# A change to a kernel

A Trainium2 kernel in raw Bass. Each change is traced through the code before it is run; then its result is given, and at the end why.

## The inputs

The reference program's inputs, by name, type and shape:

~~~text
L0_attn_a_x: float32 [2, 2048, 256]
L0_attn_a_Wq: float32 [256, 1024]
L0_attn_a_Wk: float32 [256, 1024]
L0_attn_a_Wv: float32 [256, 1024]
L0_attn_a_Wo: float32 [1024, 256]
L0_attn_a_bo: float32 [256]
L0_attn_b_W_q: float32 [256, 256]
L0_attn_b_W_k: float32 [256, 256]
L0_attn_b_W_v: float32 [256, 256]
L0_attn_b_W_o: float32 [256, 256]
L0_attn_b_log_c: float32 []
L0_attn_b_beta: float32 []
L0_attn_b_attention_bias: float32 []
L0_ffn_W_lin: float32 [256, 256]
L0_ffn_b_lin: float32 [256]
L0_ffn_gate_w: float32 [8, 256]
L0_ffn_left: float32 [8, 256, 4]
L0_ffn_right: float32 [8, 4, 256]
~~~

## The kernel

This version passes the check below. Parts that the changes do not touch are left out, as marked.

~~~python
from contextlib import ExitStack
import concourse.bass as bass
from concourse import mybir
F32 = mybir.dt.float32
F32R = mybir.dt.float32r
BF16 = mybir.dt.bfloat16
U32 = mybir.dt.uint32
ALU = mybir.AluOpType
ACT = mybir.ActivationFunctionType
AX = mybir.AxisListType
P = 128
BATCH, SEQ, D = 2, 2048, 256
TB = SEQ // P
NT = BATCH * TB
KC = D // P
LN_EPS = 1e-5
BANK = 512
# ... lines 18 to 52 left out
def stage_ln_stats(nc, env, name):
    with ExitStack() as ctx:
# ... lines 55 to 57 left out
        step = env.ctx.enter_context(nc.semaphore(f"{name}_step"))
# ... lines 59 to 86 left out
E, R = 8, 4
NB_OUT = D + E + E * R
def stage_ffn(nc, env, name, w_cat, right_aug, out=None):
# ... lines 90 to 92 left out
    with ExitStack() as ctx:
        def sb(n, shape, dt=F32):
            return ctx.enter_context(nc.sbuf_tensor(f"{name}_{n}", shape, dt))
        def sem(n):
            return env.ctx.enter_context(nc.semaphore(f"{name}_{n}"))
# ... lines 98 to 103 left out
        prob, rest, hit, first, second = (sb(n, [P, NT, E]) for n in ("prob", "rest", "hit", "first", "second"))
# ... lines 105 to 110 left out
        step, shifted, exp_done, tl_done = sem("step"), sem("shifted"), sem("exp_done"), sem("tl_done")
# ... lines 112 to 152 left out
        def _(dve):
            def normalize(t, j, first_quad=False):
                if not first_quad:
                    dve.wait_ge(xT_done, t - 3)
                nc.vector.tensor_scalar(xn[:, j, :], tiles_of_X(t), env.mean[:, bass.ds(t, 1)],
                                        env.rstd[:, bass.ds(t, 1)], ALU.subtract, ALU.mult).then_inc(xn_done, 1)
            def base(t, j, first_quad, last_quad):
# ... lines 160 to 162 left out
                nc.vector.tensor_tensor(tiles_of_X(t), ps_joint(j, 0, D), tiles_of_X(t), ALU.add).then_inc(base_added, 1)
# ... lines 164 to 169 left out
            def then(ins):
                done[0] += 1
                ins.then_inc(step, 1)
                dve.wait_ge(step, done[0])
# ... lines 174 to 180 left out
            nc.vector.tensor_tensor(prob[:, :, :], logits, of_row(0), ALU.subtract).then_inc(shifted, 1)
# ... lines 182 to 212 left out
        def _(act):
            nc.scalar.preload_act_table_set("exp_and_others")
            def transposed(t, j, first_quad=False):
# ... lines 216 to 218 left out
                nc.scalar.activation(xnT[:, j, :], ps_xT(j), ACT.Copy).then_inc(xT_copied, 1)
            def raws(t, j, first_quad, last_quad):
                act.wait_ge(joint_done, t + 1)
                nc.scalar.activation(raw[:, bass.ds(t, 1), :].rearrange("p a n -> p (a n)"), ps_joint(j, D, NB_OUT),
                                     ACT.Copy).then_inc(raw_copied, 1)
# ... lines 224 to 230 left out
            def left(q0, first_pair):
                for j in range(2):
# ... lines 233 to 235 left out
                    nc.scalar.activation(tlT[:, j, :], ps_tlT(j), ACT.Copy).then_inc(tlT_copied, 1)
# ... lines 237 to 288 left out
def stage_attn_a(nc, env, wqk, wv, wo, bo, slopes):
# ... lines 290 to 300 left out
    NV, NQK = 4, 16
# ... lines 302 to 310 left out
    with ExitStack() as ctx:
        def sb(n, shape, dt=F32):
            return ctx.enter_context(nc.sbuf_tensor(f"a_{n}", shape, dt))
        def sem(n):
            return env.ctx.enter_context(nc.semaphore(f"a_{n}"))
# ... lines 316 to 343 left out
        scores_done, max_done, nmax_done = sem("scores_done"), sem("max_done"), sem("nmax_done")
        exp_done, zinv_done, zrep_done = sem("exp_done"), sem("zinv_done"), sem("zrep_done")
        probT_done, act_evac, dve_evac = sem("probT_done"), sem("act_evac"), sem("dve_evac")
        zT_done, zT_copied, av_done, oT_done = sem("zT_done"), sem("zT_copied"), sem("av_done"), sem("oT_done")
        op_done, x_added = sem("op_done"), sem("x_added")
        passed = sem("passed")
        block = ctx.enter_context(nc.Block())
        PT_BANKS = (4, 5, 7)
        def bank(i, a=0, b=BANK):
            return env.psum[:, i * BANK + a:i * BANK + b]
        def ps_scores(c, width):
            return env.psum[:, (c % 2) * 2 * BANK:(c % 2) * 2 * BANK + width]
        def evacuate(eng, copy, u, g, dve_side):
            h, it = u % 2, u // 2
            il = it % 2
            for i, (a, z) in enumerate(evacs[u]):
# ... lines 360 to 362 left out
                eng.wait_ge(probT_done, g * NEV + e + 1)
                if it % 2 == 0 and i == 0 or (it % 2 == 0 and count(on_dve, e) == count(on_dve, evac0[u]) and dve_side):
                    if it >= 2:
                        eng.wait_ge(av_done, g * NIB + it // 2)
                    else:
                        eng.wait_ge(av_done, g * NIB)
                src = bank(PT_BANKS[e % 3], 0, (z - a) * P).rearrange("p (j i) -> p j i", i=P)
                copy(pT[:, h, a:z, il * P:(il + 1) * P], src).then_inc(dve_evac if dve_side else act_evac, 1)
        @block.sync
        def _(sp):
            sp.dma_start(bo_sb[:, :], bo.to_broadcast([P, D])).then_inc(consts, 16)
            sp.dma_start(slope_sb[:, :], slopes.to_broadcast([P, HA])).then_inc(consts, 16)
            with sp.Fori(0, BATCH) as b:
                with sp.Fori(0, PAIRS) as hp:
# ... lines 377 to 383 left out
                    sp.dma_start(wv_sb[:, :, :], wv[bass.ds(hp, 1)].rearrange("a p c d -> p (a c) d")).then_inc(w_loaded, 16)
                    sp.wait_ge(op_done, g * NIB)
                    sp.dma_start(wo_sb[:, :], wo[bass.ds(hp, 1)].rearrange("a p d -> p (a d)")).then_inc(wo_loaded, 16)
# ... lines 387 to 395 left out
        def _(dve):
            dve.wait_ge(consts, 32)
            dve.wait_ge(iota_done, 1)
            with dve.Fori(0, BATCH) as b:
                with dve.Fori(0, TB // 4) as quad:
                    for j in range(4):
# ... lines 402 to 404 left out
                        nc.vector.tensor_scalar(xn[:, j, :], xt, env.mean[:, bass.ds(t, 1)],
                                                env.rstd[:, bass.ds(t, 1)], ALU.subtract, ALU.mult).then_inc(xn_done, 1)
# ... lines 407 to 411 left out
                with dve.Fori(0, PAIRS) as hp:
# ... lines 413 to 418 left out
                    for v in range(NQK):
                        blk, h, t = v // 4, v // 2 % 2, v % 2
                        cols = slice(blk * BANK, (blk + 1) * BANK)
                        ps = bank((NV + v) % 4)
                        dve.wait_ge(hi_done, g * NQK + v + 1)
                        if t == 0:
                            nc.vector.tensor_tensor(q_st[DH:P, h, cols], ps[DH:P, :], q_st[DH:P, h, cols].bitcast(F32),
                                                    ALU.subtract).then_inc(lo_done, 1)
                        else:
                            nc.vector.tensor_tensor(k_lo[:, h, cols], ps, k_hi[:, h, cols].bitcast(F32),
                                                    ALU.subtract).then_inc(lo_done, 1)
                    dve.wait_ge(bias_done, (g + 1) * 2)
                    for s in range(STEPS):
                        u = s
                        if u < UNITS:
# ... lines 434 to 438 left out
                            for i, (a, z) in enumerate(chunks[u]):
                                dve.wait_ge(scores_done, g * NCH + chunk0[u] + i + 1)
                                dve.sem_inc(passed, 1)
# ... lines 442 to 462 left out
                        for ib in range(NIB):
                            if av_step[ib] + 1 == s:
                                dve.wait_ge(av_done, g * NIB + ib + 1)
# ... lines 466 to 472 left out
                            if op_step[ib] + 1 == s:
# ... lines 474 to 476 left out
                                nc.vector.tensor_tensor(xt, bank(6), xt, ALU.add).then_inc(x_added, 1)
# ... lines 478 to 481 left out
        def _(act):
            nc.scalar.preload_act_table_set("exp_and_others")
            with act.Fori(0, BATCH) as b:
# ... lines 485 to 490 left out
                with act.Fori(0, PAIRS) as hp:
                    g = b * PAIRS + hp
                    act.wait_ge(av_done, g * NIB)
                    for v in range(NV):
                        act.wait_ge(proj_done, g * NPROJ + v + 1)
                        nc.scalar.activation(v_sb[:, 4 * v:4 * v + 4, :],
                                             bank(v).rearrange("p (t d) -> p t d", t=4), ACT.Copy).then_inc(v_copied, 1)
                    act.wait_ge(scores_done, g * NCH)
# ... lines 499 to 504 left out
                    for s in range(STEPS):
# ... lines 506 to 512 left out
                        for ib in range(NIB):
                            if av_step[ib] == s:
                                act.wait_ge(av_done, g * NIB + ib + 1)
                                act.wait_ge(oT_done, g * NIB + ib)
                                nc.scalar.activation(zT[:, :], bank(6, IB, BANK), ACT.Copy).then_inc(zT_copied, 1)
# ... lines 518 to 520 left out
        def _(pe):
            pe.wait_ge(mask_done, 2)
            with pe.Fori(0, BATCH) as b:
# ... lines 524 to 532 left out
                pe.sem_inc(passed, 1)
                with pe.Fori(0, PAIRS) as hp:
# ... lines 535 to 557 left out
                    def scores(u):
                        it, h = u // 2, u % 2
                        rows = slice(it * P, (it + 1) * P)
                        for i, (a, z) in enumerate(chunks[u]):
# ... lines 562 to 574 left out
                            last.then_inc(scores_done, 1)
# ... lines 576 to 592 left out
                    def product_with_v(ib):
# ... lines 594 to 609 left out
                        last.then_inc(av_done, 1)
# ... lines 611 to 629 left out
HB, DB = 16, 16
GUARD = 1e-5
FLOOR = 1e-12
AUG = DB + 2
SPLITS = 7
Q_PARTS = {"h": (0, 7, 3), "m": (1, 5, 3), "l": (2, 6, 3)}
K_PARTS = {"h": (3, 6, 1), "m": (0, 2, 1), "l": (2, 7, 4)}
KST = SPLITS * AUG
COLS = SEQ
NCHK = TB
# ... lines 640 to 647 stand in the diff
    n = len(slots)
    return [next(d for d in range(1, n + 1) if slots[(i - d) % n] == slots[i]) for i in range(n)]
A_BACK, Y_BACK = reuse(A_SLOTS), reuse(Y_SLOTS)
MAX_SHIFT = 80.0
MAX_DIST = 14.4
def stage_attn_b(nc, env, w_qkv, w_o, scalars, ra_scratch, x_scratch, kv_scratch):
    with ExitStack() as ctx:
        def sb(n, shape, dt=F32):
            return ctx.enter_context(nc.sbuf_tensor(f"b_{n}", shape, dt))
        def sem(n):
# ... lines 658 to 664 stand in the diff
        sq = tiles[:, 6, 0:2 * 3 * D].rearrange("p (j n) -> p j n", j=2)
        osq = tiles[:, 10:12, :].rearrange("p a n -> p (a n)")
        oT = tiles[:, 12, 0:2 * D].rearrange("p (j n) -> p j n", j=2)
        wo_sb = tiles[:, 13, 0:KC * D].rearrange("p (c n) -> p c n", c=KC)
        ra_rep = sb("ra_rep", [P, 2, SEQ])
        qT = sb("qT", [KST, 2, SEQ], BF16)
        kT = sb("kT", [KST, 2, SEQ], BF16)
# ... lines 672 to 677 stand in the diff
        zinv = sb("zinv", [P, TB])
        sc = sb("sc", [P, 24])
        NS_Q, E_K, EN_K, CAP_K = range(4)
        tmp = tiles[:, 6, :].rearrange("p (i n) -> p i n", n=TB * HB)
        nsq = tiles[:, 7, 0:3 * TB * HB].rearrange("p (i n) -> p i n", n=TB * HB)
        ons = tiles[:, 8, 0:3 * TB * HB].rearrange("p (i n) -> p i n", n=TB * HB)
        raT = tiles[:, 9, 0:2 * P].rearrange("p (c k) -> p c k", c=2)
# ... lines 685 to 691 stand in the diff
        S = {n: sem(n) for n in names}
        block = ctx.enter_context(nc.Block())
        def bank(i, a=0, b=BANK):
            return env.psum[:, i * BANK + a:i * BANK + b]
        def half_ps(j):
            return env.psum[:, j * 2 * BANK:(j + 1) * 2 * BANK]
        (LOGC, BETA, C, SC, NEG_S, SHIFT, XMAX, ONE, MINUS1, C2, NEG_C) = range(11)
        def col(i, n=1):
# ... lines 700 to 714 stand in the diff
            if SQUARES[k] != name:
                return
            eng.wait_ge(S["a_ready"], g * NCHK + k + 1)
# ... lines 718 to 735 stand in the diff
            def sync():
# ... lines 737 to 785 stand in the diff
            with sp.Fori(0, BATCH) as b:
                sp.wait_ge(S["x_added"], b * TB)
                sp.dma_start(w_in, w_qkv.rearrange("(c p) n -> p c n", p=P)).then_inc(S["w_loaded"], 16)
                xs = x_scratch.rearrange("(t p) d -> p t d", p=P)
                for q in range(4):
                    ts = slice(q * NT // 4, (q + 1) * NT // 4)
                    sp.dma_start(xs[:, ts, :], env.X[:, ts, :]).then_inc(S["x_saved"], 16)
                sp.wait_ge(S["raT_copied"], b + 1)
# ... lines 794 to 835 stand in the diff
                for q in range(4):
                    ts = slice(q * NT // 4, (q + 1) * NT // 4)
                    sp.dma_start(env.X[:, ts, :], xs[:, ts, :]).then_inc(S["x_back"], 16)
                sp.wait_ge(S["x_back"], (b + 1) * 64)
                sp.sem_inc(S["passed"], 1)
        @block.gpsimd
        def _(pool):
            count = [0]
            nc.gpsimd.memset(v_aug[:, :, :, :], 0.0).then_inc(S["zeroed"], 1)
            pool.wait_ge(S["zeroed"], 1)
            nc.gpsimd.memset(v_aug[:, :, :, DB:DB + 1], 1.0).then_inc(S["zeroed"], 1)
            pool.wait_ge(S["zeroed"], 2)
            with pool.Fori(0, BATCH) as b:
                pool.wait_ge(S["v_ready"], b + 1)
# ... lines 850 to 862 stand in the diff
            def link(ins):
                n_chain[0] += 1
                ins.then_inc(S["chain"], 1)
# ... lines 866 to 901 left out
            base = [None, 0]
            def chained(ins):
# ... lines 904 to 911 stand in the diff
                def normalize(t):
                    if t >= 4:
                        dve.wait_ge(S["xT_done"], b * TB + t - 3)
# ... lines 915 to 924 stand in the diff
                        normalize(t)
                    if t % 4 == 3 and t >= 7:
# ... lines 927 to 936 left out
                chained(nc.vector.tensor_tensor(n2, n2, nsq[:, 0:2, :], ALU.mult))
                nc.vector.tensor_copy(arr[:, NS_Q, :], n2[:, 0, :])
                chained(nc.vector.tensor_scalar(x2, n2, col(NEG_C), 1.0, ALU.mult, ALU.add))
                chained(nc.vector.tensor_scalar(x2, x2, FLOOR, None, ALU.max))
                nc.vector.tensor_scalar(arr[:, CAP_K, :], x2[:, 1, :], 1.0 / GUARD, None, ALU.mult)
                chained(nc.vector.reciprocal(tmp[:, 7, :], x2[:, 1, :]))
                nc.vector.reciprocal(ons[:, 2, :], x2[:, 0, :]).then_inc(S["ra_done"], 1)
                chained(nc.vector.tensor_scalar(arr[:, E_K, :], tmp[:, 7, :], col(C2), None, ALU.mult))
                nc.vector.tensor_tensor(arr[:, EN_K, :], n2[:, 1, :], arr[:, E_K, :], ALU.mult)
                chained(nc.vector.tensor_tensor(f2[:, 1, :], f2[:, 1, :], arr[:, E_K, :], ALU.mult))
                chained(nc.vector.tensor_scalar(f2[:, 1, :], f2[:, 1, :], -2.0, None, ALU.mult))
# ... lines 948 to 960 stand in the diff
                    if back < 8 and (k >= back or not first):
                        dve.wait_ge(*summed(g, k - back))
                    for s in range(2):
                        dve.wait_ge(S["scores_done"], g * 2 * NCHK + 2 * k + s + 1)
                        nc.vector.scalar_tensor_tensor(out=a[:, s * HALF:(s + 1) * HALF],
                                                       in0=ra_rep[:, j, s * HALF:(s + 1) * HALF], scalar=cap[:, j, k:k + 1],
                                                       in1=half_ps(s), op0=ALU.min, op1=ALU.mult).then_inc(S["scores_read"], 1)
                def clamp(g, k, j):
                    a = a_slot(k, j)
                    dve.wait_ge(S["scores_read"], g * 2 * NCHK + 2 * k + 2)
                    nc.vector.tensor_scalar(a, a, 1.0, 1.0 + GUARD, ALU.add, ALU.max).then_inc(S["a_ready"], 1)
                def group_copied(g, i, j):
                    dve.wait_ge(S["grpT_done"], g * 4 + i + 1)
                    dst = (qT, kT)[i // 2][:, j, (i % 2) * 1024:(i % 2 + 1) * 1024]
                    nc.vector.tensor_copy(dst, bank(6 + (i + 1) % 2).bitcast(BF16)[0:KST, :]).then_inc(S["grp_copied"], 1)
                def out_copy(g):
                    dve.wait_ge(S["av_done"], av((g + 1) * NCHK))
                    dve.wait_ge(S["oT_done"], g)
                    nc.vector.tensor_copy(o_sb[:, :], out_bank(g_par)).then_inc(S["o_copied"], 1)
                def out_scale(g, h):
                    dve.wait_ge(S["oT_done"], g + 1)
                    o = bank(6).rearrange("p (c i d) -> p i c d", c=4, i=4)
                    z = zinv[:, :].rearrange("p (i c) -> p i c", c=4)
# ... lines 984 to 990 stand in the diff
                def out_bank(par):
                    return bank(4 + par)
# ... lines 993 to 995 left out
                def head(h, j, first, last):
                    nonlocal g_par
                    g = b * HB + h
                    dve.wait_ge(S[f"ra_loaded{j}"], (g - j) * 8 + 16)
                    dve.wait_ge(S["pool_step"], (g + 1) * PREP)
                    for k in range(NCHK):
                        argument(g, k, j, first)
                        if k:
                            square_by(dve, nc.vector, "D", g, k - 1, j)
                        clamp(g, k, j)
                        if not last and 8 <= k < 12:
                            group_copied(g + 1, k - 8, 1 - j)
                        if not first and k == 12:
                            g_par = 1 - j
                            out_copy(g - 1)
                        if not first and k == 14:
                            out_scale(g - 1, h - 1)
                    square_by(dve, nc.vector, "D", g, NCHK - 1, j)
                g_par = 0
                dve.wait_ge(S["x_saved"], (b + 1) * 64)
                dve.wait_ge(S["kv_saved"], (b + 1) * 32)
                head(0, 0, True, False)
                with dve.Fori(0, HB // 2 - 1) as i:
                    head(i * 2 + 1, 1, False, False)
                    head(i * 2 + 2, 0, False, False)
                head(HB - 1, 1, False, True)
                g = b * HB + HB
                g_par = 1
# ... lines 1024 to 1030 stand in the diff
                nc.vector.reduce_sum(ons[:, 0, :], osq.rearrange("p (n d) -> p n d", d=DB), AX.X).then_inc(S["osum_done"], 1)
                dve.wait_ge(S["oroot_done"], b + 1)
# ... lines 1033 to 1041 stand in the diff
                    xt = env.X[:, bass.ds(b * TB + t, 1), :].rearrange("p a d -> p (a d)")
                    nc.vector.tensor_tensor(xt, bank(2 + t % 2, 0, D), xt, ALU.add).then_inc(S["x_added"], 1)
                while base[1] < FACTORS:
                    chained(nc.vector.tensor_copy(col(T + 10), col(ONE)))
                assert base[1] == FACTORS, base[1]
                dve.wait_ge(S["x_added"], (b + 1) * TB)
        @block.scalar
        def _(act):
# ... lines 1050 to 1058 left out
            with act.Fori(0, BATCH) as b:
                act.wait_ge(S["x_added"], b * TB)
                for q in range(TB // 4 + 1):
                    if q < TB // 4:
                        act.wait_ge(S["xT_done"], b * TB + 4 * q + 4)
                        for c in range(KC):
                            nc.scalar.activation(xnT[:, c, q * BANK:(q + 1) * BANK], bank(4 + c), ACT.Copy
                                                 ).then_inc(S["xT_copied"], 1)
                    for t in range(max(4 * q - 4, 0), 4 * q):
                        act.wait_ge(S["proj_done"], b * TB + t + 1)
                        ps = half_ps(t % 2)[:, 0:3 * D]
# ... lines 1070 to 1077 stand in the diff
                nc.scalar.activation(tmp[:, 3:5, :], tmp[:, 0:2, :], ACT.Tanh).then_inc(S["th_all"], 1)
                act.wait_ge(S["raT_done"], b + 1)
# ... lines 1080 to 1107 stand in the diff
                            roots(g, n + 1, j)
                        elif not last:
                            roots(g + 1, 0, 1 - j)
                        weights(g, n, j)
                NB = NCHK // BATCHED
                act.wait_ge(S["x_saved"], (b + 1) * 64)
                act.wait_ge(S["kv_saved"], (b + 1) * 32)
                roots(b * HB, 0, 0)
                act_head(b * HB, 0, False)
                with act.Fori(0, HB // 2 - 1) as i:
# ... lines 1118 to 1122 left out
                nc.scalar.activation(ons[:, 1, :], ons[:, 0, :], ACT.Sqrt).then_inc(S["oroot_done"], 1)
                for t in range(TB):
# ... lines 1125 to 1127 left out
                    nc.scalar.activation(oT[:, t % 2, :], bank(t % 2, 0, D), ACT.Copy).then_inc(S["loT_copied"], 1)
        @block.tensor
        def _(pe):
            pe.sem_inc(S["av_done"], AHEAD)
            with pe.Fori(0, BATCH) as b:
                for q in range(TB // 4 + 1):
# ... lines 1134 to 1143 left out
                    for t in range(4 * q - 4, 4 * q):
                        if t >= 2:
                            pe.wait_ge(S["tok_copied"], b * TB + t - 1)
# ... lines 1147 to 1155 left out
                pe.wait_ge(S["tok_copied"], (b + 1) * TB)
                pe.wait_ge(S["raT_copied"], b + 1)
                def group(g, i, j):
                    if i == 0:
                        pe.wait_ge(S["stack_done"], g + 1)
                    pe.wait_ge(S["grp_copied"], g * 4 + max(i - 1, 0))
                    ps = bank(6 + (i + 1) % 2).bitcast(BF16)
                    for t in range(8):
                        src = stack[:, i // 2, (i % 2) * 8 + t, :, :].rearrange("p s d -> p (s d)")
                        last = nc.tensor.transpose(ps[0:KST, t * P:(t + 1) * P], src, env.ident_bf[:, :])
                    last.then_inc(S["grpT_done"], 1)
                def scores(g, k, j, first):
                    for s in range(2):
                        n = g * 2 * NCHK + 2 * k + s
                        if first and k == 0:
                            pe.wait_ge(S["scores_read"], g * 2 * NCHK)
                        elif k > 0:
                            pe.wait_ge(S["scores_read"], n - 1)
                        else:
                            pe.wait_ge(S["scores_read"], g * 2 * NCHK - (1 - s))
                        for i in range(2):
                            cs = slice(s * HALF + i * BANK, s * HALF + (i + 1) * BANK)
# ... lines 1178 to 1187 stand in the diff
                                                y_slot(k, j)[:, i * BANK:(i + 1) * BANK],
                                                start=(k == 0), stop=(k == NCHK - 1), skip_group_check=True)
                    last.then_inc(S["av_done"], 1)
                def out_transposes(g, grouped):
                    pe.wait_ge(S["o_copied"], g + 1)
                    pe.wait_ge(S["grp_copied"], grouped)
                    for c in range(4):
                        last = nc.tensor.transpose(bank(6, c * P, (c + 1) * P), o_sb[:, c * P:(c + 1) * P], env.ident[:, :])
                    last.then_inc(S["oT_done"], 1)
# ... lines 1197 to 1210 stand in the diff
                            if k == 9:
                                pe.wait_ge(S["o_done"], g * 4 - 4 if not first else g * 4)
                                pe.wait_ge(S["scores_read"], g * 2 * NCHK)
                            group(g + 1, k - 8, 1 - j)
                        if not first and k == 13:
                            out_transposes(g - 1, (g + 2) * 4 if not last else (g + 1) * 4)
# ... lines 1217 to 1227 stand in the diff
                out_transposes(g - 1, g * 4)
                pe.wait_ge(S["o_scaled"], b + 1)
                pe.wait_ge(S["wo_loaded"], (b + 1) * 16)
                def transpose_out(t):
# ... lines 1232 to 1238 stand in the diff
                for t in range(TB):
                    if t + 1 < TB:
                        transpose_out(t + 1)
# ... lines 1242 to 1244 left out
                    for c in range(KC):
                        last = nc.tensor.matmul(bank(2 + t % 2, 0, D), oT[:, t % 2, c * P:(c + 1) * P], wo_sb[:, c, :],
# ... lines 1247 to 1249 left out
def program(nc, x, wqk, wv, wo, bo, slopes, w_cat, right_aug, w_qkv, w_o, scalars, out):
    ra_scratch = nc.dram_tensor("ra_scratch", (BATCH, TB * HB, P), F32).ap()
    x_scratch = nc.dram_tensor("x_scratch", (BATCH * SEQ, D), F32).ap()
    kv_scratch = nc.dram_tensor("kv_scratch", (BATCH, 2, P, TB * D), F32).ap()
# ... lines 1254 to 1295 left out
~~~

## The check

Each version is built for the chip and then run in the instruction-level simulator with its race detector on. The run must end, and the outputs must be finite and agree with the reference within bounds. A version can fail by a data race, a semaphore race, a deadlock, NaN or inf, wrong values, a read of memory that it has not written, or a refusal by the build. The simulator fills memory that was never written with NaN and refuses most reads of bytes that still belong to an earlier tile.

## Change 1, to the kernel above

~~~diff
--- before.py
+++ after.py
@@ -640,8 +640,9 @@
 HALF = COLS // 2
 BATCHED = 4
 SQUARES = "DDPD" * 4
-A_SLOTS = [6, 7, 8, 9, 14, 2] * 2 + [6, 7, 8, 9, 14] * 4
-Y_SLOTS = [10, 11, 12, 13, 15, 16, 17, 18, 3, 4, 5] * 2 + [10, 11, 12, 13, 15, 16, 17, 18, 3, 4]
+A_SLOTS = [6, 7, 8, 9, 14, 2, 5] * 2 + [6, 7, 8, 9, 14, 2] * 3
+Y_PAIRS = [3, 10, 12, 15, 3, 17, 10, 12, 3, 15, 17, 10, 3, 12, 15, 17]
+Y_SLOTS = [s + i for s in Y_PAIRS for i in range(2)]
 AHEAD = 16
 V_LAG = 10
 def reuse(slots):
@@ -658,7 +659,8 @@
             return env.ctx.enter_context(nc.semaphore(f"b_{n}"))
         tiles = sb("tiles", [P, 15, COLS])
         x_ring = env.X[:, :, :].rearrange("p t d -> p (t d)").rearrange("p (s n) -> p s n", n=COLS)
-        tok = tiles[:, 0:6, :].rearrange("p s n -> p (s n)").rearrange("p (a t d) -> p a t d", a=3, d=D)
+        tok = tiles[:, 0:6, :].rearrange("p s n -> p (s n)").rearrange("p (a h t d) -> p a h t d", a=3, h=HB, d=DB)
+        out_tok = tiles[:, 2:4, :].rearrange("p s n -> p (s n)").rearrange("p (t d) -> p t d", d=D)
         xnT = tiles[:, 10:10 + KC, :]
         xn = tiles[:, 12, :].rearrange("p (j d) -> p j d", d=D)[:, 0:4, :]
         w_in = tiles[:, 13, 0:KC * 3 * D].rearrange("p (c n) -> p c n", c=KC)
@@ -672,6 +674,8 @@
         v_aug = sb("v_aug", [P, 2, TB, 32])
         cap = sb("cap", [P, 2, TB])
         aug = sb("aug", [P, 2, TB, AUG])
+        k_raw = sb("k_raw", [P, TB * DB])
+        v_raw = sb("v_raw", [P, TB * DB])
         stack = sb("stack", [P, 2, TB, SPLITS, AUG], BF16)
         arr = sb("arr", [P, 4, TB * HB])
         o_sb = sb("o_sb", [P, BANK])
@@ -685,7 +689,7 @@
         names = ("scal_loaded scal chain w_loaded wo_loaded zeroed xn_done xT_done xT_copied proj_done tok_copied "
                  "sq_done nsq_done root_all x_all th_all ra_done raT_done raT_copied ra_stored ra_loaded0 ra_loaded1 "
                  "pool_step stack_done grpT_done grp_copied "
-                 "x_saved x_back tok_done kv_saved k_loaded v_loaded0 v_loaded1 v_ready scores_done scores_read a_ready sq_D sq_P "
+                 "x_saved x_back tok_done kv_saved k_loaded v_loaded v_ready scores_done scores_read a_ready sq_D sq_P "
                  "root_done sum0 sum1 sum2 sum3 sum4 sum5 sum6 sum7 ln_done w_done av_done "
                  "o_copied oT_done o_done osq_done osum_done oroot_done o_scaled loT_done loT_copied out_done "
                  "x_added gz_done arr_freed passed").split()
@@ -700,15 +704,18 @@
             return sc[:, i:i + n]
         def a_slot(k, j):
             return tiles[:, A_SLOTS[j * NCHK + k], :]
-        def y_slot(k, j):
+        def y_slot(k, j, n=1):
             s = Y_SLOTS[j * NCHK + k]
-            return tiles[:, s, :] if s < 15 else x_ring[:, s - 15, :]
+            slots = tiles[:, s:s + n, :] if s < 15 else x_ring[:, s - 15:s - 15 + n, :]
+            return slots.rearrange("p s n -> p (s n)")
         def av(n):
             return n + AHEAD
         def y_free(g, k, j):
             return av(g * NCHK + k + 1 - Y_BACK[j * NCHK + k])
         def summed(g, k):
             return S[f"sum{k % 8}"], (g * (NCHK // 8) + k // 8 + 1) * 16
+        def pairs_to(g, k):
+            return g * (NCHK // 2) + k // 2 + 1
         def squared(g, k):
             return g * SQUARES.count(SQUARES[k]) + SQUARES[:k].count(SQUARES[k])
         def square_by(eng, engine, name, g, k, j):
@@ -718,18 +725,18 @@
             eng.wait_ge(S["av_done"], y_free(g, k, j))
             a = a_slot(k, j)
             engine.tensor_tensor(y_slot(k, j), a, a, ALU.mult).then_inc(S["sq_" + name], 1)
-        PREP = 16
+        PREP = 17
         def squares(eng, engine, g, n, j):
             for k in range(n * BATCHED, (n + 1) * BATCHED):
                 square_by(eng, engine, "P", g, k, j)
         def sums(eng, engine, g, n, j):
             for k in range(n * BATCHED, (n + 1) * BATCHED):
-                eng.wait_ge(S["root_done"], g * NCHK + k + 1)
+                eng.wait_ge(S["root_done"], pairs_to(g, k))
                 eng.sem_inc(S["passed"], 1)
                 engine.dma_start(y_slot(k, j), a_slot(k, j), accum_op=ALU.add).then_inc(S[f"sum{k % 8}"], 16)
-        def prep(eng, engine, b, h, j, alone):
+        def prepare(eng, engine, b, h, j, part, alone=False):
             g = b * HB + h
-            n = [0]
+            n = [(0, 6, 10)[part]]
             def step(ins):
                 n[0] += 1
                 ins.then_inc(S["pool_step"], 1)
@@ -737,49 +744,63 @@
                 eng.wait_ge(S["pool_step"], g * PREP + n[0])
                 eng.sem_inc(S["passed"], 1)
             def of(i):
-                return arr[:, i, :].rearrange("p (t h) -> p t h", h=HB)[:, :, bass.ds(h, 1)]
-            def toks(i):
-                return tok[:, i, :, :].rearrange("p t (h d) -> p t h d", d=DB)[:, :, bass.ds(h, 1), :].rearrange(
-                    "p t a d -> p t (a d)")
-            if not alone:
-                squares(eng, engine, g - 1, 0, 1 - j)
-            if not (isinstance(h, int) and h < 2):
-                eng.wait_ge(S["scores_read"], (g - 1) * 2 * NCHK)
-                eng.sem_inc(S["passed"], 1)
-            step(engine.tensor_copy(cap[:, j, :].unsqueeze(2), of(CAP_K)))
-            step(engine.tensor_copy(aug[:, 0, :, 0:DB], toks(0)))
-            step(engine.tensor_copy(aug[:, 0, :, DB:DB + 1], of(NS_Q)))
-            step(engine.memset(aug[:, 0, :, DB + 1:AUG], 1.0))
-            step(engine.tensor_copy(aug[:, 1, :, DB:DB + 1], of(E_K)))
-            step(engine.tensor_copy(aug[:, 1, :, DB + 1:AUG], of(EN_K)))
-            if alone:
-                engine.tensor_copy(aug[:, 1, :, 0:DB], toks(1)).then_inc(S["k_loaded"], 16)
-            eng.wait_ge(S["k_loaded"], (g + 1) * 16)
-            sync()
-            eng.wait_ge(S["grpT_done"], g * 4)
-            eng.sem_inc(S["passed"], 1)
-            for part in "hml":
+                return arr[:, i, bass.ds(h * TB, TB)].unsqueeze(2)
+            def rows(i):
+                return tok[:, i, bass.ds(h, 1), :, :].rearrange("p a t d -> p (a t) d")
+            def split(p):
                 for i, places in enumerate((Q_PARTS, K_PARTS)):
-                    a, z, d = places[part]
+                    a, z, d = places[p]
                     dst = stack[:, i, :, a:z:d, :]
                     step(engine.tensor_copy(dst, aug[:, i, :, :].unsqueeze(2).to_broadcast(list(dst.shape))))
-                if part == "l":
-                    break
+            def rest(p):
+                for i, places in enumerate((Q_PARTS, K_PARTS)):
+                    step(engine.tensor_tensor(aug[:, i, :, :], aug[:, i, :, :], stack[:, i, :, places[p][0], :],
+                                              ALU.subtract))
+            if part == 0:
+                step(engine.tensor_copy(aug[:, 0, :, 0:DB], rows(0)))
+                step(engine.tensor_copy(aug[:, 0, :, DB:DB + 1], of(NS_Q)))
+                step(engine.memset(aug[:, 0, :, DB + 1:AUG], 1.0))
+                step(engine.tensor_copy(aug[:, 1, :, DB:DB + 1], of(E_K)))
+                step(engine.tensor_copy(aug[:, 1, :, DB + 1:AUG], of(EN_K)))
+                if alone:
+                    k = rows(1)
+                else:
+                    eng.wait_ge(S["k_loaded"], (b * (HB - 1) + h) * 16)
+                    eng.sem_inc(S["passed"], 1)
+                    k = k_raw[:, :].rearrange("p (t d) -> p t d", d=DB)
+                step(engine.tensor_copy(aug[:, 1, :, 0:DB], k))
                 sync()
-                for i, places in enumerate((Q_PARTS, K_PARTS)):
-                    step(engine.tensor_tensor(aug[:, i, :, :], aug[:, i, :, :], stack[:, i, :, places[part][0], :],
-                                              ALU.subtract))
+            elif part == 1:
+                eng.wait_ge(S["grpT_done"], g * 4)
+                eng.sem_inc(S["passed"], 1)
+                split("h")
                 sync()
-            sync()
-            assert n[0] == PREP, n[0]
-            eng.sem_inc(S["stack_done"], 1)
+                rest("h")
+                sync()
+            else:
+                if not (isinstance(h, int) and h < 2):
+                    eng.wait_ge(S["scores_read"], (g - 1) * 2 * NCHK)
+                    eng.sem_inc(S["passed"], 1)
+                step(engine.tensor_copy(cap[:, j, :].unsqueeze(2), of(CAP_K)))
+                split("m")
+                sync()
+                rest("m")
+                sync()
+                split("l")
+                sync()
+                eng.sem_inc(S["stack_done"], 1)
+            assert n[0] == (6, 10, 17)[part], n[0]
+        def take_v(eng, engine, b, h, j, alone=False):
+            g = b * HB + h
             if alone:
-                engine.tensor_copy(v_aug[:, j, :, 0:DB], toks(2)).then_inc(S["v_ready"], 1)
-                return
-            for i in range(NCHK // BATCHED):
-                if i:
-                    squares(eng, engine, g - 1, i, 1 - j)
-                sums(eng, engine, g - 1, i, 1 - j)
+                v = tok[:, 2, bass.ds(h, 1), :, :].rearrange("p a t d -> p (a t) d")
+            else:
+                eng.wait_ge(S["av_done"], av((g - 1) * NCHK))
+                eng.sem_inc(S["passed"], 1)
+                eng.wait_ge(S["v_loaded"], (b * (HB - 1) + h) * 16)
+                eng.sem_inc(S["passed"], 1)
+                v = v_raw[:, :].rearrange("p (t d) -> p t d", d=DB)
+            engine.tensor_copy(v_aug[:, j, :, 0:DB], v).then_inc(S["v_ready"], 1)
         @block.sync
         def _(sp):
             sp.dma_start(sc[:, LOGC:BETA + 1], scalars.to_broadcast([P, 2])).then_inc(S["scal_loaded"], 16)
@@ -794,42 +815,37 @@
                 sp.dma_start(ra_scratch[bass.ds(b, 1)].rearrange("a (c p) k -> p (a c) k", p=P), raT
                              ).then_inc(S["ra_stored"], 16)
                 sp.wait_ge(S["ra_stored"], (b + 1) * 16)
-                kv = kv_scratch[bass.ds(b, 1)].rearrange("b a p (t d) -> p (b a) t d", d=D)
+                kv = kv_scratch[bass.ds(b, 1)].rearrange("b a p (h n) -> p (b a) h n", h=HB)
                 sp.wait_ge(S["tok_done"], b + 1)
                 for i in range(2):
-                    sp.dma_start(kv[:, i, :, :], tok[:, 1 + i, :, :]).then_inc(S["kv_saved"], 16)
+                    sp.dma_start(kv[:, i, :, :], tok[:, 1 + i, :, :, :].rearrange("p h t d -> p h (t d)")
+                                 ).then_inc(S["kv_saved"], 16)
                 sp.wait_ge(S["kv_saved"], (b + 1) * 32)
                 def of_head(i, h):
-                    return kv[:, i, :, :].rearrange("p t (h d) -> p t h d", d=DB)[:, :, bass.ds(h, 1), :].rearrange(
-                        "p t a d -> p t (a d)")
+                    return kv[:, i, bass.ds(h, 1), :].rearrange("p a n -> p (a n)")
                 def load_k(h):
-                    g = b * HB + h
-                    sp.wait_ge(S["pool_step"], g * PREP)
-                    sp.dma_start(aug[:, 1, :, 0:DB], of_head(0, h)).then_inc(S["k_loaded"], 16)
-                def load_v(h, j):
-                    g = b * HB + h
-                    sp.wait_ge(S["av_done"], av((g - 1) * NCHK))
-                    sp.dma_start(v_aug[:, j, :, 0:DB], of_head(1, h)).then_inc(S[f"v_loaded{j}"], 16)
+                    sp.wait_ge(S["pool_step"], (b * HB + h - 1) * PREP + 6)
+                    sp.dma_start(k_raw[:, :], of_head(0, h)).then_inc(S["k_loaded"], 16)
+                def load_v(h):
+                    sp.wait_ge(S["v_ready"], b * HB + h)
+                    sp.dma_start(v_raw[:, :], of_head(1, h)).then_inc(S["v_loaded"], 16)
                 def load_ra(h, j):
                     g = b * HB + h
                     if not (isinstance(h, int) and h < 2):
                         sp.wait_ge(S["scores_read"], (g - 1) * 2 * NCHK)
                     else:
                         sp.wait_ge(S["scores_read"], b * HB * 2 * NCHK)
-                    src = ra_scratch[bass.ds(b, 1)].rearrange("a (t h) k -> (a h) t k", h=HB)[bass.ds(h, 1)]
-                    sp.dma_start(ra_rep[:, j, :].rearrange("p (t k) -> p t k", k=P), src.to_broadcast([P, TB, P])
-                                 ).then_inc(S[f"ra_loaded{j}"], 16)
+                    src = ra_scratch[bass.ds(b, 1)].rearrange("a (h t) k -> (a h) (t k)", h=HB)[bass.ds(h, 1)]
+                    sp.dma_start(ra_rep[:, j, :], src.to_broadcast([P, SEQ])).then_inc(S[f"ra_loaded{j}"], 16)
                 load_ra(0, 0)
                 load_k(1)
+                load_v(1)
                 load_ra(1, 1)
-                sp.dma_start(v_aug[:, 1, :, 0:DB], of_head(1, 1)).then_inc(S["v_loaded1"], 16)
                 with sp.Fori(0, HB // 2 - 1) as i:
-                    load_k(i * 2 + 2)
-                    load_ra(i * 2 + 2, 0)
-                    load_v(i * 2 + 2, 0)
-                    load_k(i * 2 + 3)
-                    load_ra(i * 2 + 3, 1)
-                    load_v(i * 2 + 3, 1)
+                    for j in range(2):
+                        load_k(i * 2 + 2 + j)
+                        load_v(i * 2 + 2 + j)
+                        load_ra(i * 2 + 2 + j, j)
                 sp.wait_ge(S["av_done"], av((b + 1) * HB * NCHK))
                 sp.dma_start(wo_sb, w_o.rearrange("(c p) n -> p c n", p=P)).then_inc(S["wo_loaded"], 16)
                 sp.wait_ge(S["x_saved"], (b + 1) * 64)
@@ -850,13 +866,29 @@
                 pool.wait_ge(S["x_saved"], (b + 1) * 64)
                 pool.wait_ge(S["kv_saved"], (b + 1) * 32)
                 pool.sem_inc(S["passed"], 1)
-                prep(pool, nc.gpsimd, b, 1, 1, False)
-                with pool.Fori(0, HB // 2 - 1) as i:
-                    prep(pool, nc.gpsimd, b, i * 2 + 2, 0, False)
-                    prep(pool, nc.gpsimd, b, i * 2 + 3, 1, False)
-                for n in range(NCHK // BATCHED):
-                    squares(pool, nc.gpsimd, b * HB + HB - 1, n, 1)
-                    sums(pool, nc.gpsimd, b * HB + HB - 1, n, 1)
+                for part in range(3):
+                    prepare(pool, nc.gpsimd, b, 1, 1, part)
+                def pool_head(h, j, next_head, next_but_one):
+                    g = b * HB + h
+                    last = NCHK // BATCHED - 1
+                    for n in range(last + 1):
+                        sums(pool, nc.gpsimd, g, n, j)
+                        if n < last:
+                            squares(pool, nc.gpsimd, g, n + 1, j)
+                        elif next_head:
+                            squares(pool, nc.gpsimd, g + 1, 0, 1 - j)
+                        if n == 2 and next_head:
+                            take_v(pool, nc.gpsimd, b, h + 1, 1 - j)
+                        if n > 0 and next_but_one:
+                            prepare(pool, nc.gpsimd, b, h + 2, j, n - 1)
+                squares(pool, nc.gpsimd, b * HB, 0, 0)
+                pool_head(0, 0, True, True)
+                with pool.Fori(0, HB // 2 - 2) as i:
+                    pool_head(i * 2 + 1, 1, True, True)
+                    pool_head(i * 2 + 2, 0, True, True)
+                pool_head(HB - 3, 1, True, True)
+                pool_head(HB - 2, 0, True, False)
+                pool_head(HB - 1, 1, False, False)
         @block.vector
         def _(dve):
             n_chain = [0]
@@ -904,8 +936,6 @@
                 base[1] += 1
                 ins.then_inc(S["chain"], 1)
                 dve.wait_ge(S["chain"], base[0] + base[1])
-            def t3(x):
-                return x.rearrange("p t (h d) -> p t h d", d=DB)
             with dve.Fori(0, BATCH) as b:
                 base[0], base[1] = b * FACTORS + n0, 0
                 dve.wait_ge(S["x_added"], b * TB)
@@ -915,10 +945,10 @@
                     nc.vector.tensor_scalar(xn[:, t % 4, :], env.X[:, bass.ds(b * TB + t, 1), :].rearrange("p a d -> p (a d)"),
                                             env.mean[:, bass.ds(b * TB + t, 1)], env.rstd[:, bass.ds(b * TB + t, 1)],
                                             ALU.subtract, ALU.mult).then_inc(S["xn_done"], 1)
-                nh = nsq.rearrange("p a (t h) -> p a t h", h=HB)
+                nh = nsq.rearrange("p a (h t) -> p a h t", h=HB)
                 def square_norms(t):
                     dve.wait_ge(S["sq_done"], b * TB + t + 1)
-                    nc.vector.reduce_sum(nh[:, :, t, :], sq[:, t % 2, :].rearrange("p (a h d) -> p a h d", a=3, d=DB),
+                    nc.vector.reduce_sum(nh[:, :, :, t], sq[:, t % 2, :].rearrange("p (a h d) -> p a h d", a=3, d=DB),
                                          AX.X).then_inc(S["nsq_done"], 1)
                 for t in range(TB + 4):
                     if t < TB:
@@ -948,13 +978,15 @@
                 chained(nc.vector.reciprocal(tmp[:, 2, :], tmp[:, 2, :]))
                 chained(nc.vector.tensor_scalar(tmp[:, 2, :], tmp[:, 2, :], col(XMAX), 1.0, ALU.mult, ALU.min))
                 for i, f in enumerate((3, 4, 2)):
-                    dst = tok[:, i, :, :].rearrange("p t n -> p (t n)").rearrange("p (n d) -> p n d", d=DB)
+                    dst = tok[:, i, :, :, :].rearrange("p h t d -> p (h t) d")
                     chained(nc.vector.tensor_tensor(dst, dst, tmp[:, f, :].unsqueeze(2).to_broadcast([P, TB * HB, DB]),
                                                     ALU.mult))
                 dve.sem_inc(S["tok_done"], 1)
                 dve.wait_ge(S["zeroed"], 2)
                 dve.wait_ge(S["av_done"], av(b * HB * NCHK))
-                prep(dve, nc.vector, b, 0, 0, True)
+                for part in range(3):
+                    prepare(dve, nc.vector, b, 0, 0, part, True)
+                take_v(dve, nc.vector, b, 0, 0, True)
                 def argument(g, k, j, first):
                     a = a_slot(k, j)
                     back = A_BACK[j * NCHK + k]
@@ -984,7 +1016,7 @@
                     nc.vector.reciprocal(z.unsqueeze(3), o[:, :, :, DB:DB + 1]).then_inc(S["arr_freed"], 1)
                     dve.wait_ge(S["arr_freed"], g + 1)
                     for i in range(4):
-                        dst = t3(tok[:, 0, 4 * i:4 * i + 4, :])[:, :, bass.ds(h, 1), :].rearrange("p t a d -> p t (a d)")
+                        dst = tok[:, 0, bass.ds(h, 1), 4 * i:4 * i + 4, :].rearrange("p a t d -> p (a t) d")
                         last = nc.vector.tensor_tensor(dst, o[:, i, :, 0:DB],
                                                        z[:, i, :].unsqueeze(2).to_broadcast([P, 4, DB]), ALU.mult)
                         last.then_inc(S["o_done"], 1)
@@ -1024,7 +1056,7 @@
                 out_copy(g - 1)
                 out_scale(g - 1, HB - 1)
                 dve.wait_ge(S["o_done"], g * 4)
-                o_all = tok[:, 0, :, :].rearrange("p t n -> p (t n)")
+                o_all = tok[:, 0, :, :, :].rearrange("p h t d -> p (h t d)")
                 dve.wait_ge(S["av_done"], av(g * NCHK))
                 nc.vector.tensor_tensor(osq, o_all, o_all, ALU.mult).then_inc(S["osq_done"], 1)
                 dve.wait_ge(S["osq_done"], b + 1)
@@ -1033,9 +1065,9 @@
                 chained(nc.vector.tensor_scalar(ons[:, 1, :], ons[:, 1, :], col(SC), 1e-30, ALU.mult, ALU.max))
                 chained(nc.vector.reciprocal(ons[:, 0, :], ons[:, 1, :]))
                 chained(nc.vector.tensor_scalar(ons[:, 1, :], ons[:, 0, :], col(XMAX), 1.0, ALU.mult, ALU.min))
-                o3 = o_all.rearrange("p (n d) -> p n d", d=DB)
-                nc.vector.tensor_tensor(o3, o3, ons[:, 1, :].unsqueeze(2).to_broadcast([P, TB * HB, DB]), ALU.mult
-                                        ).then_inc(S["o_scaled"], 1)
+                nc.vector.tensor_tensor(out_tok.rearrange("p t (h d) -> p h t d", d=DB), tok[:, 0, :, :, :],
+                                        ons[:, 1, :].rearrange("p (h t) -> p h t", h=HB).unsqueeze(3).to_broadcast(
+                                            [P, HB, TB, DB]), ALU.mult).then_inc(S["o_scaled"], 1)
                 for t in range(TB):
                     dve.wait_ge(S["out_done"], b * TB + t + 1)
                     dve.wait_ge(S["x_back"], (b + 1) * 64)
@@ -1070,8 +1102,8 @@
                         if t >= 2:
                             act.wait_ge(S["nsq_done"], b * TB + t - 1)
                         nc.scalar.activation(sq[:, t % 2, :], ps, ACT.Square).then_inc(S["sq_done"], 1)
-                        nc.scalar.activation(tok[:, :, t, :], ps.rearrange("p (a n) -> p a n", a=3), ACT.Copy
-                                             ).then_inc(S["tok_copied"], 1)
+                        nc.scalar.activation(tok[:, :, :, t, :].rearrange("p a h d -> p (a h) d"),
+                                             ps.rearrange("p (n d) -> p n d", d=DB), ACT.Copy).then_inc(S["tok_copied"], 1)
                 act.wait_ge(S["nsq_done"], (b + 1) * TB)
                 nc.scalar.activation(tmp[:, 0:3, :], nsq, ACT.Sqrt).then_inc(S["root_all"], 1)
                 act.wait_ge(S["x_all"], b + 1)
@@ -1080,28 +1112,27 @@
                 nc.scalar.activation(raT, bank(6, 0, 2 * P).rearrange("p (c k) -> p c k", c=2), ACT.Copy
                                      ).then_inc(S["raT_copied"], 1)
                 def root(g, k, j):
-                    act.wait_ge(S["sq_" + SQUARES[k]], squared(g, k) + 1)
-                    y = y_slot(k, j)
+                    for i in range(k, k + 2):
+                        act.wait_ge(S["sq_" + SQUARES[i]], squared(g, i) + 1)
+                    y = y_slot(k, j, 2)
                     nc.scalar.activation(y, y, ACT.Sqrt, bias=-1.0).then_inc(S["root_done"], 1)
                 def log(g, k, j):
-                    act.wait_ge(*summed(g, k))
-                    y = y_slot(k, j)
+                    for i in range(k, k + 2):
+                        act.wait_ge(*summed(g, i))
+                    y = y_slot(k, j, 2)
                     nc.scalar.activation(y, y, ACT.Ln).then_inc(S["ln_done"], 1)
                 def weight(g, k, j):
-                    act.wait_ge(S["ln_done"], g * NCHK + k + 1)
-                    y = y_slot(k, j)
+                    act.wait_ge(S["ln_done"], pairs_to(g, k))
+                    y = y_slot(k, j, 2)
                     nc.scalar.activation(y, y, ACT.Exp, bias=col(SHIFT), scale=col(NEG_S)).then_inc(S["w_done"], 1)
                 def roots(g, n, j):
-                    for k in range(n * BATCHED, (n + 1) * BATCHED):
+                    for k in range(n * BATCHED, (n + 1) * BATCHED, 2):
                         root(g, k, j)
                 def weights(g, n, j):
                     nc.scalar.preload_act_table_set("natural_log_exp_and_others")
-                    ks = range(n * BATCHED, (n + 1) * BATCHED)
-                    for k in ks:
+                    for k in range(n * BATCHED, (n + 1) * BATCHED, 2):
                         log(g, k, j)
-                        if k > ks[0]:
-                            weight(g, k - 1, j)
-                    weight(g, ks[-1], j)
+                        weight(g, k, j)
                 def act_head(g, j, last):
                     for n in range(NB):
                         if n + 1 < NB:
@@ -1178,10 +1209,10 @@
                             last = nc.tensor.matmul(half_ps(s)[:, i * BANK:(i + 1) * BANK], kT[:, j, k * P:(k + 1) * P],
                                                     qT[:, j, cs], start=True, stop=True)
                         last.then_inc(S["scores_done"], 1)
-                def product(g, k, j, v_there=None, before=None):
-                    pe.wait_ge(S["w_done"], g * NCHK + k + 1)
+                def product(g, k, j, before=None):
+                    pe.wait_ge(S["w_done"], pairs_to(g, k))
                     if k == 0:
-                        pe.wait_ge(*v_there)
+                        pe.wait_ge(S["v_ready"], g + 1)
                         pe.wait_ge(S["o_copied"], before)
                     for i in range(4):
                         last = nc.tensor.matmul(bank(4 + j)[32 * i:32 * i + 32, :], v_aug[:, j, k, :],
@@ -1197,14 +1228,13 @@
                 for i in range(4):
                     group(b * HB, i, 0)
                 pe.wait_ge(S["grp_copied"], b * HB * 4 + 4)
-                def head(h, j, loads, first, last):
+                def head(h, j, first, last):
                     g = b * HB + h
                     for k in range(NCHK):
                         scores(g, k, j, first)
                         m = k - V_LAG
                         if m >= 0:
-                            v_there = (S["v_ready"], b + 1) if first else (S[f"v_loaded{j}"], loads * 16)
-                            product(g, m, j, v_there, g if first else g - 1)
+                            product(g, m, j, g if first else g - 1)
                         elif not first:
                             product(g - 1, m + NCHK, 1 - j)
                         if not last and 8 <= k < 12:
@@ -1217,11 +1247,11 @@
                     if not last:
                         pe.wait_ge(S["grp_copied"], (g + 2) * 4)
                         pe.sem_inc(S["passed"], 1)
-                head(0, 0, 0, True, False)
+                head(0, 0, True, False)
                 with pe.Fori(0, HB // 2 - 1) as i:
-                    head(i * 2 + 1, 1, b * (HB // 2) + i + 1, False, False)
-                    head(i * 2 + 2, 0, b * (HB // 2 - 1) + i + 1, False, False)
-                head(HB - 1, 1, b * (HB // 2) + HB // 2, False, True)
+                    head(i * 2 + 1, 1, False, False)
+                    head(i * 2 + 2, 0, False, False)
+                head(HB - 1, 1, False, True)
                 g = b * HB + HB
                 for k in range(NCHK - V_LAG, NCHK):
                     product(g - 1, k, 1)
@@ -1232,7 +1262,7 @@
                     if t >= 2:
                         pe.wait_ge(S["loT_copied"], b * TB + t - 1)
                     for c in range(KC):
-                        last = nc.tensor.transpose(bank(t % 2, c * P, (c + 1) * P), tok[:, 0, t, c * P:(c + 1) * P],
+                        last = nc.tensor.transpose(bank(t % 2, c * P, (c + 1) * P), out_tok[:, t, c * P:(c + 1) * P],
                                                    env.ident[:, :])
                     last.then_inc(S["loT_done"], 1)
                 transpose_out(0)
~~~

### Trace

1. Hunks in order.
- Slot tables: `A_SLOTS`, `Y_PAIRS`, `Y_SLOTS`.
- `tok` becomes head-major; `out_tok` views slots 2 and 3.
- `k_raw` and `v_raw` are added, 1 KiB each per partition.
- Names: `v_loaded0/1` become `v_loaded`.
- `y_slot` spans n slots; `pairs_to` counts pairs.
- `prep` becomes `prepare` in three parts (`PREP = 17`) plus `take_v`, which increments `v_ready` for every head.
- SP: K and V load into raw buffers; `load_ra` is contiguous.
- Pool: the loop becomes `pool_head`.
- DVE: norm layout, head 0 through `prepare`, output into `out_tok`.
- ACT: root, log and exp act on pairs.
- PE: `product` waits on `v_ready`; `transpose_out` reads `out_tok`.

2. Slots. `A_SLOTS` has 14 + 18 = 32 entries over {2,5,6,7,8,9,14}. `Y_SLOTS` has 32 entries over {3,4,10..13,15..18}. The sets are disjoint, and no pair crosses 14/15. `x_ring` has 32·256/2048 = 4 slots, 15 to 18, in range. Slots 0 and 1 (Q in `tok`) are in neither list; K and V, slots 2 to 5, are overwritten only after `kv_saved`, for which DVE and ACT wait.

3. Space, bytes per partition. The b tensors: 122880 tiles + 16384 ra_rep + 16384 qT/kT + 4096 v_aug + 128 cap + 2304 aug + 2048 raw + 8064 stack + 4096 arr + 2048 o_sb + 64 zinv + 96 sc = 178592. Add X 32768, mean and rstd 256 and the two identities, likely 768: 212384. The usable space is about 212,800, so about 400 bytes remain. The env allocations are left out, so this cannot be settled; what is visible fits.

4. Step counts. Part 0 makes 6 steps; part 1 takes 6 to 10 (2 splits, 2 rests); part 2 takes 10 to 17 (cap, 2, 2, 2). The assert `(6, 10, 17)[part]` holds, and DVE's `pool_step >= (g + 1) * PREP` agrees.

5. Do the raw loads overwrite early? `load_k(2)` waits for `pool_step >= 1*17+6 = 23`, which is head 1's copy out of `k_raw`. `load_v(2)` waits for `v_ready >= 2`, head 1's `take_v`. The counts `(b*15+h)*16` match 15 loads a batch. Within a batch these close.

6. Can the new Y reuse deadlock? At j=1, k=0 uses pair 8 (slot 3), previously pair 4, head g-1's k=8. DVE issues argument(1), then square(0), which needs product(g-1,8). PE issues that at k=2 after scores(2), which needs only argument(1). It closes. For k=8 (pair 12, slot 3, previously pair 8), square(8) follows argument(9); PE's k=10 scores need argument(9), then product(0) runs after weights(0). k=12 (pair 14, slot 15) reuses pair 9 and needs product(2), at PE's k=12. It moves on. `roots(g+1, 0)` needs products through k=9 of head g, given by `weights(g, 2)`, which ACT issued earlier.

7. Pool order inside a head. At n=2 it issues sums(8..11), squares(14), `take_v` (needs `av_done` of head g-1, complete at PE's k=9), then part 1 of head h+2, needing `grpT_done >= (g+2)*4`, met at PE's k=11. Part 2 at n=3 waits for `scores_read` of head h, so `cap` is not overwritten while in use. Heads run 0, 1..12, 13, 14, 15. The steady state is ordered.

8. `v_ready` changed meaning. Who still waits on it by the old count? Pool's batch loop keeps `pool.wait_ge(S["v_ready"], b + 1)`. Formerly one increment a batch came from DVE after its head-0 prep, so the wait held Pool until DVE left `aug` and `stack`. Now DVE gives one and Pool's `take_v` gives fifteen: after batch 0 the value is 16. At b=0 the wait for 1 still means DVE's head 0. At b=1 the wait is for 2, long satisfied.

9. What else holds Pool at b=1? `x_saved >= 128` and `kv_saved >= 64`. The saves of X start early. The kv saves follow SP's `sp.wait_ge(S["tok_done"], b + 1)`, and DVE runs `dve.sem_inc(S["tok_done"], 1)` before its `prepare(dve, nc.vector, b, 0, 0, part, True)`. So both signals stem from a point before DVE's preparation of head 16.

10. The accesses then. Pool's `prepare(pool, nc.gpsimd, b, 1, 1, 0)` begins with `step(engine.tensor_copy(aug[:, 0, :, 0:DB], rows(0)))`, with no wait ahead of it in part 0. DVE's head 16 writes the same `aug[:, 0, :, 0:DB]`, then reads it in split("h") and rewrites it in rest("h") and rest("m"). No printed chain runs from those DVE instructions to Pool's copy: part 1's `grpT_done` wait and part 0's `k_loaded` wait both come after it. They are separate engines, which the Trainium skill's architecture page says synchronise only through semaphores and treats unsynced access to shared memory as a hazard. The two kv DMAs may take longer than DVE's short steps, so values may happen to survive; that duration is no ordering.

11. Semaphore side of the same hole. Both engines increment `pool_step`, so DVE's sync at 272+6 and SP's `load_k(1)` wait for 278 could be met by a mix of Pool's and DVE's increments. This is a semaphore race too. Pool's increment comes at completion of the copy, after its write to `aug`, so the memory conflict is met first.

12. Remaining places. `out_tok` (slots 2, 3) is written after `av_done` for all heads, which follows through w_done and the sums every reader of A slot 2 and user of Y slot 3. Head-major norms, `ons` and `of(i)` use h*16+t throughout. `load_ra`'s `(h t) k` regrouping matches. The ACT pair waits cover both squares and both sums, and `pairs_to` agrees with one increment per pair.

13. Weighing. The stale `b + 1` threshold leaves Pool's first copy into `aug` of batch 1 unordered with DVE's head-0 preparation on every schedule. A data race on `aug` is forecast, with a semaphore race on `pool_step` as the near alternative; space is a small residual.

Verdict before the run: it fails with a data race (chance of passing: 9 in 100).

### Result

The version failed with a data race.

~~~text
RaceCondition: Single-core race (core 0)
WRITE(b_aug) without proper synchronization with prior op READ(b_aug) which is DVE instruction #5366, but this WRITE is only synchronized with DVE instructions through #5359.
Prior Instruction I-5591 : DVE TensorCopy out=[dt.bfloat16@b_stack_set:[[4032, 128], [126, 16], [54, 3], [1, 18]]] in=[dt.float32@b_aug_set:[[576, 128], [18, 16], [0, 3], [1, 18]]]  update:S[b_pool_step]++1
Current Instruction I-4128 :  PL TensorCopy out=[dt.float32@b_aug_set:[[576, 128], [18, 16], [1, 16]]] in=[dt.float32@b_tiles_set+256:[[30720, 128], [1, 256]]]  update:S[b_pool_step]++1
~~~

## Trying a fix

Steps 8 to 10 found this: Pool's I-4128 writes `b_aug` while DVE's I-5591, the Q copy of `split("h")`, is unordered, Pool being synchronised only through #5359. The stale count `b + 1` must become `b * HB + 1`, DVE's own increment; other printed `v_ready` waits already count heads.

~~~diff
--- before.py
+++ after.py
@@ -863,5 +863,5 @@
             pool.wait_ge(S["zeroed"], 2)
             with pool.Fori(0, BATCH) as b:
-                pool.wait_ge(S["v_ready"], b + 1)
+                pool.wait_ge(S["v_ready"], b * HB + 1)
                 pool.wait_ge(S["x_saved"], (b + 1) * 64)
                 pool.wait_ge(S["kv_saved"], (b + 1) * 32)
~~~

At b=1 the wait becomes 17: sixteen increments from batch 0, then DVE's `take_v`, which follows the last `sync()` of its preparation. Pool's `aug` writes and `pool_step` increments then come after DVE's. At b=0 the count stays 1. DVE's increment needs nothing from Pool in that batch, so no cycle arises, and space is unchanged. The remaining risk is a later fault in batch 1 that this race hid. Chance of passing: 88 in 100.

The patched version passed the check.

The patched version passed the check but was not run on a chip. The patch cures the fault: at b=1 Pool now waits for DVE's own `v_ready` increment, which follows the whole preparation. The hold also covers DVE's last copy into `v_aug`, just as the kernel before the change did. Nothing of the change is given up, and the printed waits on `v_ready` show no further place to mend.

## Why change 1 failed

The deciding rule is in the Trainium skill's architecture page: engines synchronise only through semaphores, and unsynced access to shared memory is a real hazard. Before the change DVE alone incremented `v_ready`, once a batch after preparing head 0, so a wait for `b + 1` held Pool back. After it, the increments of batch 0 already meet that wait at b=1, so on a chip Pool's copy into `aug` could land before DVE's reads and corrupt `stack`; whether a chip's timing does so was not tried.

The trace in hindsight. The forecast was right, and by the real cause. Steps 8 to 10 decided it, and they hold.

The counts 23, 278, 15 loads a batch and 178592 bytes recount correctly.

Step 3 rested on left-out env allocations; since the build ran, the result settles space. The slot-reuse question in step 6 is settled for the simulator by the patched version. The semaphore race on `pool_step` in step 11 is absent from the patched version: in batch 1 Pool makes no increment until `v_ready` reaches 17, which comes after DVE's 17 steps. That the memory conflict would come first was an expectation the message bore out.

To carry over. When a semaphore gains increments, recompute every remaining wait on it, for the later rounds of a loop as well as for the first. Then name what still orders the first access behind that wait.
